# A change to a kernel

A Trainium2 kernel in Tile for eight cores. Each change is traced through the code before it is run; then its result is given, and at the end why.

## The inputs

From the reference program:

~~~python
kernel_name = 'mk_adj_preln_d1_adj_r2_7eca2c'
_drawn_inputs = setup_float32
def setup_float32(seed: int=0):
    np.random.seed(seed)
    _w = jnp.asarray
    def _rec_inputs():
        import jax
        import jax.numpy as jnp
        _gk = jax.random.key(0)
        x = -0.0002928 + 1 * jax.random.normal(jax.random.fold_in(_gk, 1), (8, 1024, 256), jnp.float32)
        _a = jax.random.bernoulli(jax.random.fold_in(_gk, 2), 0.00390625, (1024, 1024))
        _af = _a.astype(jnp.float32)
        adj = _af
        return (x, adj)
    x, adj = _rec_inputs()
    def _L0_gnn_setup():
        import jax, jax.numpy as jnp
        import numpy as np
        B, N, D, H = (4, 1024, 256, 8)
        HD = D // H
        key = jax.random.key(0)
        ks = jax.random.split(key, 10)
        x = jax.random.normal(ks[0], (B, N, D), dtype=jnp.float32)
        adj = (jax.random.uniform(ks[1], (N, N)) < 0.1).astype(jnp.float32)
        s = 1.0 / np.sqrt(D)
        Wq = jax.random.normal(ks[2], (D, D), dtype=jnp.float32) * s
        Wk = jax.random.normal(ks[3], (D, D), dtype=jnp.float32) * s
        Wv = jax.random.normal(ks[4], (D, D), dtype=jnp.float32) * s
        Wo = jax.random.normal(ks[5], (D, D), dtype=jnp.float32) * s
        bq = jnp.zeros((D,), jnp.float32)
        bk = jnp.zeros((D,), jnp.float32)
        bv = jnp.zeros((D,), jnp.float32)
        bo = jnp.zeros((D,), jnp.float32)
        return {'x': x, 'adj': adj, 'Wq': Wq, 'bq': bq, 'Wk': Wk, 'bk': bk, 'Wv': Wv, 'bv': bv, 'Wo': Wo, 'bo': bo}
    _L0_gnn_all = _L0_gnn_setup()
    _L0_gnn_in = {k: v for k, v in _L0_gnn_all.items() if k in ('Wq', 'bq', 'Wk', 'bk', 'Wv', 'bv', 'Wo', 'bo')}
    del _L0_gnn_all
    return {'x': x, 'adj': adj, 'L0_gnn_Wq': _L0_gnn_in['Wq'], 'L0_gnn_bq': _L0_gnn_in['bq'], 'L0_gnn_Wk': _L0_gnn_in['Wk'], 'L0_gnn_bk': _L0_gnn_in['bk'], 'L0_gnn_Wv': _L0_gnn_in['Wv'], 'L0_gnn_bv': _L0_gnn_in['bv'], 'L0_gnn_Wo': _L0_gnn_in['Wo'], 'L0_gnn_bo': _L0_gnn_in['bo']}
def setup_float32(seed=0):
    import zlib
    import numpy as np
    out = dict(_drawn_inputs(seed))
    spreads = {'L0_gnn_bq': (0.0, 0.664),
     'L0_gnn_bk': (0.0, 0.8),
     'L0_gnn_bv': (0.0, 0.1),
     'L0_gnn_bo': (0.0, 0.1)}
    factors = {}
    for name, (base, spread) in spreads.items():
        noise = np.random.default_rng([zlib.crc32(name.encode()), seed]).standard_normal(out[name].shape)
        drawn = base * np.exp(spread * noise) if base else spread * noise
        out[name] = jnp.asarray(drawn.astype(out[name].dtype))
    for name, factor in factors.items():
        out[name] = (out[name] * factor).astype(out[name].dtype)
    return out
def setup_inputs():
    return {k: jnp.asarray(v).astype(jnp.bfloat16) for k, v in setup_float32(0).items()}
~~~

## The kernel

This version passes the check below. Parts that the changes do not touch are left out, as marked.

~~~python
import math
import concourse.bass as bass
import concourse.tile as tile
from concourse import mybir
BF = mybir.dt.bfloat16
F32 = mybir.dt.float32
ACT = mybir.ActivationFunctionType
ALU = mybir.AluOpType
AX = mybir.AxisListType
N, D, H, HD = 1024, 256, 8, 32
NT = 8
EPS = 1e-5
SCALE = 1.0 / math.sqrt(HD)
CHUNKS = [(0, 2), (2, 2), (4, 2), (6, 1), (7, 1)]
# ... lines 15 to 20 stand in the diff
def kernel(tc, ins, outs):
    nc = tc.nc
    out = outs[0]
    with tc.sbuf_pool(name="const", bufs=1) as cp:
        oki, kept = fast(tc, ins, out, cp)
# ... lines 26 to 31 stand in the diff
    engines = {
        mybir.EngineType.PE, mybir.EngineType.DVE, mybir.EngineType.Activation, mybir.EngineType.Pool,
    }
    with (
        tc.sbuf_pool(name="work", bufs=2) as wp,
        tc.sbuf_pool(name="escore", bufs=EBUFS) as ep,
        tc.psum_pool(name="psS", bufs=2) as psS,
        tc.psum_pool(name="psX", bufs=2) as psX,
        tc.psum_pool(name="psA", bufs=1) as psA,
        tc.manual_schedule(engines=engines),
    ):
        xs = cp.tile([128, NT, D], BF, name="xs")
        xv = x[0].rearrange("(p t) d -> p t d", t=NT)
        W = {}
        for nm in ("Wq", "Wk", "Wv", "Wo"):
            W[nm] = cp.tile([128, 2, D], BF, name=nm)
        def loadw(eng, nm):
            eng.dma_start(out=W[nm][:], in_=ins["L0_gnn_" + nm].rearrange("(c p) e -> p c e", p=128))
        adjs = cp.tile([128, NT, N], BF, name="adjs")
        av_ = adj.rearrange("(p t) k -> p t k", t=NT)
        bqk = cp.tile([128, 3, 2], BF, name="bqk")
        bo = cp.tile([128, D], BF, name="bo")
        def loadb(eng, j, nm):
            eng.dma_start(out=bqk[:, j, :], in_=ins["L0_gnn_" + nm].rearrange("(c p) -> p c", p=128))
        nc.sync.dma_start(out=xs[:, 0:1, :], in_=xv[:, 0:1, :])
        nc.scalar.dma_start(out=xs[:, 1:2, :], in_=xv[:, 1:2, :])
# ... lines 58 to 60 left out
        nc.sync.dma_start(out=xs[:, 2:4, :], in_=xv[:, 2:4, :])
        loadw(nc.sync, "Wq")
        loadw(nc.sync, "Wk")
        nc.sync.dma_start(out=xs[:, 4:8, :], in_=xv[:, 4:8, :])
# ... lines 65 to 70 left out
        nc.sync.dma_start(out=bo[:], in_=ins["L0_gnn_bo"][:].partition_broadcast(128))
        ident = cp.tile([128, 128], BF, name="ident")
        onesf = cp.tile([128, 128], BF, name="onesf")
        onesn = cp.tile([128, 128], BF, name="onesn")
        nc.gpsimd.memset(onesf[:], 1.0)
        nc.gpsimd.affine_select(
            out=ident[:], in_=onesf[:], pattern=[[-1, 128]], compare_op=ALU.is_equal,
            fill=0.0, base=0, channel_multiplier=1,
        )
        zeros = cp.tile([128, 256], BF, name="zeros")
        nc.vector.memset(zeros[:], 0.0)
        epst = cp.tile([128, 1], F32, name="epst")
        nc.gpsimd.memset(epst[:], EPS)
        expo = cp.tile([128, 4], F32, name="expo")
        nc.gpsimd.memset(expo[:], -0.5)
        bqk32 = cp.tile([128, 3, 2], F32, name="bqk32")
        V = cp.tile([128, NT, H, VW], BF, name="V")
        nc.gpsimd.memset(V[:, :, :, HD : HD + 1], 1.0)
        nc.gpsimd.memset(onesn[:], 1.0 / N)
        hsum = cp.tile([128, 2, 8], BF, name="hsum")
        nc.gpsimd.memset(hsum[:], 0.0)
        for h in range(H):
            r = 32 * (h % 4)
            nc.gpsimd.memset(hsum[r : r + 32, h // 4, h : h + 1], 1.0)
        hT = cp.tile([128, 2, N], BF, name="hT")
        QT = cp.tile([128, 2, N], BF, name="QT")
        KT = cp.tile([128, 2, N], BF, name="KT")
        st = cp.tile([128, NT, 6], F32, name="st")
        mv = cp.tile([128, NT, 2], F32, name="mv")
        rstd = cp.tile([128, NT], F32, name="rstd")
        hn = cp.tile([128, NT, D], BF, name="hn")
        AT = cp.tile([128, NT, N], BF, name="AT")
        lone = cp.tile([128, NT], F32, name="lone")
# ... lines 104 to 125 stand in the diff
                begun.add(0)
                nc.tensor.matmul(
                    spare[0][:, 272:512], lhsT=zeros[:, 0:128], rhs=zeros[:, 0:240],
# ... lines 129 to 217 stand in the diff
        bndb = cp.tile([8, 1], BF, name="bndb")
        okm = cp.tile([1, 1], F32, name="okm")
        okall = cp.tile([1, 8], F32, name="okall")
        okf = cp.tile([1, 1], F32, name="okf")
        oki = cp.tile([1, 1], mybir.dt.int32, name="oki")
        def guard_sq(i, hg, half):
# ... lines 224 to 268 stand in the diff
                    kt = kt0 + kj
                    nc.tensor.matmul(
# ... lines 271 to 291 stand in the diff
            new = (ci, hg) not in accs
            if (ci, hg) in fresh:
                fresh.remove((ci, hg))
                new = True
            elif new:
                accs[ci, hg] = psA.tile([128, 512], F32, name=f"acc{hg}")
            acc = spare[0] = accs[ci, hg]
            for i in (2 * hp + 1, 2 * hp):
                for kj in range(4 // nt):
                    for q in range(nt):
                        o = q * 4 * VW + i * VW
                        nc.tensor.matmul(
                            acc[:, o : o + VW], lhsT=Es[k][:, i, kj, q * 128 : q * 128 + 128],
# ... lines 305 to 362 stand in the diff
                )
                if flag:
                    inc += cc.remote_dma_broadcast_einops(
                        okall[:], okm[:], remote_sem=cc.sems[0], repeat="R p f -> S p (R f)"
                    )
# ... lines 368 to 503 stand in the diff
    with (
        tc.sbuf_pool(name="fb", bufs=1) as fp,
        tc.sbuf_pool(name="fbw", bufs=1) as fw,
        tc.psum_pool(name="fbS", bufs=1) as fS,
        tc.psum_pool(name="fbX", bufs=1) as fX,
    ):
        mine = fp.tile([128, NT, D], BF, name="fmine")
        Qh = fp.tile([HD, H, N], BF, name="Qh")
        Kh = fp.tile([HD, H, N], BF, name="Kh")
        for h in range(H):
            r = 32 * (h % 4)
            nc.sync.dma_start(out=Qh[:, h, :], in_=QT[r : r + 32, h // 4, :])
            nc.sync.dma_start(out=Kh[:, h, :], in_=KT[r : r + 32, h // 4, :])
        with tc.For_i(0, NT) as t:
            madd = fw.tile([128, NT, 128], F32, name="madd")
            nc.vector.tensor_scalar(
                madd[:], adjs[:, bass.ds(t, 1), :].rearrange("q o (p t) -> q (o t) p", t=NT), 1.0, 1e9,
                ALU.subtract, ALU.mult,
            )
            on = fw.tile([128, D], BF, name="fon")
            for h in range(H):
                S = fS.tile([128, N], F32, name="fS")
                for c in range(2):
                    nc.tensor.matmul(
                        S[:, c * 512 : c * 512 + 512], lhsT=Qh[:, h, bass.ds(t * 128, 128)],
# ... lines 529 to 531 left out
                nc.vector.scalar_tensor_tensor(
                    sm[:], S[:], SCALE, madd[:].rearrange("q t p -> q (t p)"), ALU.mult, ALU.add
# ... lines 534 to 564 left out
        every = fp.tile([128, 8, NT, D], BF, name="fevery")
        with tc.collective(replica_groups=[list(range(8))], shared_outs=[every[:]], sems=1) as cc:
            inc = cc.remote_dma_broadcast_einops(
                every[:], mine[:], remote_sem=cc.sems[0], repeat="R p t d -> S p R t d"
            )
            cc.wait_inc(cc.sems[0], inc, acquire=[every[:]])
        nc.sync.dma_start(out=out.rearrange("r (p t) d -> p r t d", t=NT), in_=every[:])
~~~

## The check

Each version is built for the chip and then run in the instruction-level simulator with its race detector on. The run must end, and the outputs must be finite and agree with the reference within bounds. A version can fail by a data race, a semaphore race, a deadlock, NaN or inf, wrong values, a read of memory that it has not written, or a refusal by the build. The simulator fills memory that was never written with NaN and refuses most reads of bytes that still belong to an earlier tile. Tile gives a tile its slot at its first write; tiles of one tag take their slots in the order in which the code first writes them, while other ready work may be reordered; a deadlock over slots is found when the kernel is built.

## Change 1, to the kernel above

~~~diff
--- before.py
+++ after.py
@@ -15,6 +15,8 @@
 VW = HD + 1
 GROUPS = [(0, 1), (2,), (3,), (4,)]
 EBUFS = 8
+FLAG = 1
+T0 = 6600
 SAFE = 30.0
 def input_shard_spec():
     return {"x": (("core_a", "core_b", "hbm"), None, None)}
@@ -26,6 +28,75 @@
         ok = nc.values_load(oki[:], min_val=0, max_val=1)
         with tc.If(ok == 0):
             fallback(tc, out, *kept)
+class Task:
+    def __init__(self, eng, dur, prio, fn, deps, ring=None, frees=None, fixed=None, flex=False, after=0):
+        self.eng, self.dur, self.prio, self.fn, self.deps = eng, dur, prio, fn, deps
+        self.ring, self.frees, self.fixed, self.flex, self.after = ring, frees, fixed, flex, after
+        self.end = None
+def plan():
+    steps = []
+    for ci, (t0, nt) in enumerate(CHUNKS):
+        kts = range(0, NT, 4 // nt)
+        if ci == 0:
+            steps += [(ci, t0, nt, hg, kt0) for kt0 in kts for hg in range(2)]
+        else:
+            steps += [(ci, t0, nt, hg, kt0) for hg in range(2) for kt0 in kts]
+    ufirst = [2 * next(k for k, s in enumerate(steps) if s[0] == c) for c in range(len(CHUNKS))]
+    return ufirst, 2 * len(steps), steps, None
+def order(tasks):
+    free = {"pe": 400, "act": 2300, "dve": 2200, "pool": 2800, "dma": 0}
+    rings, ring_end, frees_left = [], {}, {}
+    for t in tasks:
+        if t.frees is not None:
+            frees_left[t.frees] = frees_left.get(t.frees, 0) + 1
+    todo, out, last_pe = list(tasks), [], 400
+    def ready(t, eng):
+        r = t.fixed if t.fixed is not None else 0
+        for d in t.deps:
+            if d.end is None:
+                return None
+            same = d.eng == eng
+            r = max(r, d.end + (0 if d.eng == "dma" else 60 if same else 220 if d.eng == "pe" else 160) + t.after)
+        if t.ring is not None and t.ring not in rings and len(rings) >= 2:
+            old = rings[-2]
+            if frees_left[old]:
+                return None
+            r = max(r, ring_end[old] + 160)
+        return r
+    while todo:
+        best = None
+        for t in todo:
+            opts = [(t.eng, t.dur if not isinstance(t.dur, tuple) else t.dur[0])]
+            if isinstance(t.eng, tuple):
+                opts = list(zip(t.eng, t.dur))
+            cand = None
+            for eng, dur in opts:
+                r = ready(t, eng)
+                if r is None:
+                    break
+                s = max(r, free[eng])
+                if cand is None or s + dur < cand[0] + cand[2]:
+                    cand = (s, eng, dur)
+            if cand and (best is None or (cand[0], t.prio) < (best[0], best[3].prio)):
+                best = (*cand, t)
+        s, eng, dur, t = best
+        if eng == "pe":
+            n = int((s - free["pe"] - 150) // 200) if free["pe"] < 60000 else 0
+            if n > 0:
+                out.append((free["pe"], "gap", min(n, 20)))
+        t.eng = eng
+        t.end = s + dur
+        if eng != "dma":
+            free[eng] = t.end
+        if t.ring is not None and t.ring not in rings:
+            rings.append(t.ring)
+        if t.frees is not None:
+            frees_left[t.frees] -= 1
+            ring_end[t.frees] = max(ring_end.get(t.frees, 0), t.end)
+        out.append((s, "task", t))
+        todo.remove(t)
+    out.sort(key=lambda e: e[0])
+    return [(k, t) for _, k, t in out]
 def fast(tc, ins, out, cp):
     nc = tc.nc
     x, adj = ins["x"], ins["adj"]
@@ -104,22 +175,17 @@
         diag = cp.tile([128, NT, 128], BF, name="diag")
         xr = cp.tile([128, NT, D], F32, name="xr")
         Vm = cp.tile([128, H * VW], BF, name="Vm")
-        def stats(t):
-            nc.vector.bn_stats(st[:, t, :], xs[:, t, :])
-        def aggr(t0, t1, eng):
-            sl = slice(t0, t1)
-            for t in range(t0, t1):
-                nc.vector.bn_aggr(mv[:, t, :], st[:, t, :])
-            if eng == "s":
-                nc.scalar.activation(rstd[:, sl], mv[:, sl, 1], ACT.Ln, bias=epst[:])
-                nc.scalar.activation(rstd[:, sl], rstd[:, sl], ACT.Exp, scale=-0.5)
-            else:
-                nc.gpsimd.tensor_scalar(rstd[:, sl], mv[:, sl, 1], EPS, None, ALU.add)
-                nc.gpsimd.tensor_tensor(rstd[:, sl], rstd[:, sl], expo[:, 0 : t1 - t0], ALU.pow)
-        def norm(t):
-            nc.vector.tensor_scalar(
-                hn[:, t, :], xs[:, t, :], mv[:, t, 0:1], rstd[:, t : t + 1], ALU.subtract, ALU.mult
-            )
+        spare = [psA.tile([128, 512], F32, name="acc0")]
+        tasks = []
+        V_, S_, G_, T_ = "dve", "act", "pool", "pe"
+        def add(eng, dur, prio, fn, deps=(), **kw):
+            t = Task(eng, dur, prio, fn, [d for d in deps if d is not None], **kw)
+            tasks.append(t)
+            return t
+        def due(u):
+            return T0 + 920 * u
+        def got(ns):
+            return add("dma", 0, 0, None, fixed=ns)
         def busy(n):
             for _ in range(n):
                 first = not begun
@@ -129,89 +195,177 @@
                     start=first, stop=False, skip_group_check=True,
                 )
         begun = set()
-        pts = {}
-        have_at, have_v = set(), set()
-        def flip(p, t):
-            if t == 2 * p:
-                pts[p] = psX.tile([128, 2, 256], BF, name="pt", tag="x")
+        tens = {}
+        x_in = {0: got(2250), 1: got(2750), 2: got(3250), 3: got(3250)}
+        x_in.update({t: x_in_rest for x_in_rest in [got(4900)] for t in range(4, 8)})
+        wq_in, wk_in, wv_in, wo_in, b_in = got(3700), got(4150), got(6900), got(12100), got(3800)
+        adj_in = {t: d for d, ts in ((got(6500), (0, 1)), (got(8500), (2, 3)), (got(11700), (4, 5, 6, 7))) for t in ts}
+        ident_in = got(2300)
+        def bias32():
+            nc.scalar.copy(bqk32[:, 0:2], bqk[:, 0:2])
+        t_bias = add(S_, 100, due(0) - 1200, bias32, [b_in])
+        t_stats, t_rstd, t_norm, t_h = {}, {}, {}, {}
+        for p in range(4):
+            base = due(4 * p) - (5200 if p == 0 else 6500)
+            def stats(t):
+                nc.vector.bn_stats(st[:, t, :], xs[:, t, :])
+            def aggr(t):
+                nc.vector.bn_aggr(mv[:, t, :], st[:, t, :])
+            def rstd_(p):
+                sl = slice(2 * p, 2 * p + 2)
+                nc.scalar.activation(rstd[:, sl], mv[:, sl, 1], ACT.Ln, bias=epst[:])
+                nc.scalar.activation(rstd[:, sl], rstd[:, sl], ACT.Exp, scale=-0.5)
+            def rstd_pool(p):
+                sl = slice(2 * p, 2 * p + 2)
+                nc.gpsimd.tensor_scalar(rstd[:, sl], mv[:, sl, 1], EPS, None, ALU.add)
+                nc.gpsimd.tensor_tensor(rstd[:, sl], rstd[:, sl], expo[:, 0:2], ALU.pow)
+            def norm(t):
+                nc.vector.tensor_scalar(
+                    hn[:, t, :], xs[:, t, :], mv[:, t, 0:1], rstd[:, t : t + 1], ALU.subtract, ALU.mult
+                )
+            def flip(p, t):
+                if t == 2 * p:
+                    tens["pt", p] = psX.tile([128, 2, 256], BF, name="pt", tag="x")
+                for kc in range(2):
+                    nc.tensor.transpose(
+                        tens["pt", p][:, kc, (t % 2) * 128 : (t % 2) * 128 + 128],
+                        hn[:, t, kc * 128 : kc * 128 + 128], ident[:],
+                    )
+            def relu(p):
+                nc.vector.tensor_scalar_max(hT[:, :, p * 256 : p * 256 + 256], tens.pop(("pt", p))[:], 0.0)
+            ag = []
+            for t in (2 * p, 2 * p + 1):
+                t_stats[t] = add(V_, 335, base, lambda t=t: stats(t), [x_in[t]])
+                ag.append(add(V_, 75, base + 400, lambda t=t: aggr(t), [t_stats[t]]))
+            if p < 2:
+                t_rstd[p] = add(S_, 450, base + 800, lambda p=p: rstd_(p), ag)
+            else:
+                t_rstd[p] = add(G_, 850, base + 800, lambda p=p: rstd_pool(p), ag)
+            fl = []
+            for t in (2 * p, 2 * p + 1):
+                t_norm[t] = add(V_, 256, base + 2200, lambda t=t: norm(t), [t_rstd[p]])
+                fl.append(add(T_, 130, base + 2800, lambda p=p, t=t: flip(p, t), [t_norm[t], ident_in],
+                              ring=(("pt", p))))
+            t_h[p] = add(V_, 331, base + 3200, lambda p=p: relu(p), fl, frees=("pt", p))
+        t_q, t_k, t_v = {}, {}, {}
+        def proj_mm(key, p, nm, hg):
+            if key not in tens:
+                tens[key] = psX.tile([128, 2, 256], F32, name="ps_p", tag="x")
             for kc in range(2):
-                nc.tensor.transpose(
-                    pts[p][:, kc, (t % 2) * 128 : (t % 2) * 128 + 128],
-                    hn[:, t, kc * 128 : kc * 128 + 128], ident[:],
-                )
-        def relu(p):
-            nc.vector.tensor_scalar_max(hT[:, :, p * 256 : p * 256 + 256], pts.pop(p)[:], 0.0)
-        def proj(p, what, eng):
+                nc.tensor.matmul(
+                    tens[key][:, (nm, hg) != key[2], :], lhsT=W[nm][:, kc, hg * 128 : hg * 128 + 128],
+                    rhs=hT[:, kc, p * 256 : p * 256 + 256], start=kc == 0, stop=kc == 1,
+                )
+        def proj_out(key, p, nm, hg, eng):
+            dst, b = (QT, 0) if nm == "Wq" else (KT, 1)
+            src = tens[key][:, (nm, hg) != key[2], :]
             cs = slice(p * 256, p * 256 + 256)
-            ps = psX.tile([128, len(what), 256], F32, name="ps_p", tag="x")
+            if eng == V_:
+                nc.vector.tensor_scalar_add(dst[:, hg, cs], src, bqk32[:, b, hg : hg + 1])
+            else:
+                nc.scalar.activation(dst[:, hg, cs], src, ACT.Identity, bias=bqk32[:, b, hg : hg + 1])
+        def project(p, what, need, engs):
+            key = ("proj", p, what[0])
             for j, (nm, hg) in enumerate(what):
-                for kc in range(2):
-                    nc.tensor.matmul(
-                        ps[:, j, :], lhsT=W[nm][:, kc, hg * 128 : hg * 128 + 128],
-                        rhs=hT[:, kc, cs], start=kc == 0, stop=kc == 1,
-                    )
-            for j, (nm, hg) in enumerate(what):
-                dst, b = (QT, 0) if nm == "Wq" else (KT, 1)
-                if eng[j] == "v":
-                    nc.vector.tensor_scalar_add(dst[:, hg, cs], ps[:, j, :], bqk32[:, b, hg : hg + 1])
-                else:
-                    nc.scalar.activation(dst[:, hg, cs], ps[:, j, :], ACT.Identity, bias=bqk32[:, b, hg : hg + 1])
-        def projv(p):
-            psv = psX.tile([128, 2, D], F32, name="ps_v", tag="x")
-            for j in range(2):
-                t = 2 * p + j
-                for kc in range(2):
-                    nc.tensor.matmul(
-                        psv[:, j, :], lhsT=hT[:, kc, t * 128 : t * 128 + 128], rhs=W["Wv"][:, kc, :],
-                        start=kc == 0, stop=kc == 1,
-                    )
-            have_v.add(p)
+                mm = add(T_, 230, need[j] - 1000, lambda nm=nm, hg=hg: proj_mm(key, p, nm, hg),
+                         [t_h[p], wq_in if nm == "Wq" else wk_in], ring=key)
+                o = add(engs[j], 392 if engs[j] == V_ else 400, need[j] - 500,
+                        lambda nm=nm, hg=hg, e=engs[j]: proj_out(key, p, nm, hg, e), [mm, t_bias], frees=key)
+                (t_q if nm == "Wq" else t_k)[p, hg] = o
+        project(0, (("Wq", 0), ("Wk", 0)), (due(0), due(0)), (V_, S_))
+        project(0, (("Wq", 1), ("Wk", 1)), (due(2), due(2)), (V_, V_))
+        for p in range(1, 4):
+            project(p, (("Wk", 0), ("Wk", 1)), (due(4 * p), due(4 * p + 2)), (V_, V_))
+        ufirst, U, steps, hold = plan()
+        for ci, p in ((1, 1), (2, 2), (3, 3)):
+            project(p, (("Wq", 0), ("Wq", 1)), (due(ufirst[ci]) - 2000, due(ufirst[ci]) - 1000), (V_, V_))
+        def projv_mm(p, j):
+            if j == 0:
+                tens["v", p] = psX.tile([128, 2, D], F32, name="ps_v", tag="x")
+            t = 2 * p + j
+            for kc in range(2):
+                nc.tensor.matmul(
+                    tens["v", p][:, j, :], lhsT=hT[:, kc, t * 128 : t * 128 + 128], rhs=W["Wv"][:, kc, :],
+                    start=kc == 0, stop=kc == 1,
+                )
+        def projv_out(p):
             o = V[:, 2 * p : 2 * p + 2, :, 0:HD].rearrange("p t h d -> p (t h) d")
-            nc.vector.tensor_copy(o, psv[:].rearrange("p t (h d) -> p (t h) d", d=HD))
-        def adj_t(t, half):
-            ks = range(4 * half, 4 * half + 4)
-            pa = psX.tile([128, 4, 128], BF, name="pa", tag="x")
-            for kt in ks:
-                nc.tensor.transpose(pa[:, kt - ks[0], :], adjs[:, t, bass.ds(kt, 128, step=NT)], ident[:])
-            have_at.add((t, half))
-            nc.vector.tensor_copy(AT[:, ks[0] : ks[0] + 4, t * 128 : t * 128 + 128], pa[:])
-        def degree(t0, nt):
-            ps = psX.tile([128, nt], F32, name="ps_deg", tag="x")
-            for j in range(nt):
-                q0 = (t0 + j) * 128
-                for kt in range(NT):
-                    nc.tensor.matmul(
-                        ps[:, j : j + 1], lhsT=AT[:, kt, q0 : q0 + 128], rhs=onesf[:, 0:1],
-                        start=kt == 0, stop=kt == NT - 1,
-                    )
-            nc.vector.tensor_single_scalar(lone[:, t0 : t0 + nt], ps[:], 0.0, ALU.is_equal)
+            nc.vector.tensor_copy(o, tens.pop(("v", p))[:].rearrange("p t (h d) -> p (t h) d", d=HD))
+        for p in range(4):
+            mm = [
+                add(T_, 230, due(4 * p + 5), lambda p=p, j=j: projv_mm(p, j), [t_h[p], wv_in], ring=("v", p))
+                for j in range(2)
+            ]
+            t_v[p] = add(V_, 600, due(4 * p + 6), lambda p=p: projv_out(p), mm, frees=("v", p))
+        t_at, t_diag = {}, {}
+        def adj_mm(t, half):
+            tens["at", t, half] = pa = psX.tile([128, 4, 128], BF, name="pa", tag="x")
+            for j in range(4):
+                nc.tensor.transpose(pa[:, j, :], adjs[:, t, bass.ds(4 * half + j, 128, step=NT)], ident[:])
+        def adj_out(t, half):
+            nc.vector.tensor_copy(
+                AT[:, 4 * half : 4 * half + 4, t * 128 : t * 128 + 128], tens.pop(("at", t, half))[:]
+            )
+        def degree_mm(t):
+            tens["deg", t] = ps = psX.tile([128, 1], F32, name="ps_deg", tag="x")
+            for kt in range(NT):
+                nc.tensor.matmul(
+                    ps[:], lhsT=AT[:, kt, t * 128 : t * 128 + 128], rhs=onesf[:, 0:1],
+                    start=kt == 0, stop=kt == NT - 1,
+                )
+        def degree_out(t):
+            nc.vector.tensor_single_scalar(lone[:, t : t + 1], tens.pop(("deg", t))[:], 0.0, ALU.is_equal)
+        def degree_diag(t):
+            nc.gpsimd.tensor_tensor(
+                diag[:, t, :], ident[:], lone[:, t : t + 1].to_broadcast([128, 128]), ALU.mult
+            )
+        for ci, (t0, nt) in enumerate(CHUNKS):
             for t in range(t0, t0 + nt):
-                nc.gpsimd.tensor_tensor(
-                    diag[:, t, :], ident[:], lone[:, t : t + 1].to_broadcast([128, 128]), ALU.mult
-                )
-        mean_ps = []
-        def mean_v(part):
+                need = due(ufirst[ci] + 1 + (3 if ci == 0 else -2) + 2 * (t - t0))
+                for half in range(2):
+                    mm = add(T_, 260, need - 800, lambda t=t, half=half: adj_mm(t, half), [adj_in[t], ident_in],
+                             ring=("at", t, half))
+                    t_at[t, half] = add(V_, 331, need - 400, lambda t=t, half=half: adj_out(t, half), [mm],
+                                        frees=("at", t, half))
+                need = due(ufirst[ci] + 6)
+                mm = add(T_, 260, need, lambda t=t: degree_mm(t), [t_at[t, 0], t_at[t, 1]], ring=("deg", t))
+                o = add(V_, 75, need + 300, lambda t=t: degree_out(t), [mm], frees=("deg", t))
+                t_diag[t] = add(G_, 300, need + 800, lambda t=t: degree_diag(t), [o])
+        def mean_mm(part):
             if part == 0:
-                mean_ps.append(psX.tile([128, H * VW], F32, name="ps_m", tag="x"))
-            for t in range(4 * part, 4 * part + 4):
-                nc.tensor.matmul(
-                    mean_ps[0][:], lhsT=onesn[:], rhs=V[:, t].rearrange("p h d -> p (h d)"),
+                tens["mean"] = psX.tile([128, H * VW], F32, name="ps_m", tag="x")
+            for t in range(2 * part, 2 * part + 2):
+                nc.tensor.matmul(
+                    tens["mean"][:], lhsT=onesn[:], rhs=V[:, t].rearrange("p h d -> p (h d)"),
                     start=t == 0, stop=t == NT - 1,
                 )
-            if part == 1:
-                nc.vector.tensor_copy(Vm[:], mean_ps[0][:])
+        mm = [
+            add(T_, 240, due(18), lambda part=part: mean_mm(part), [t_v[p] for p in range(4)], ring="mean")
+            for part in range(4)
+        ]
+        t_mean = add(V_, 340, due(19), lambda: nc.vector.tensor_copy(Vm[:], tens.pop("mean")[:]), mm, frees="mean")
         cb = cp.tile([128, D], F32, name="cb")
-        def out_bias():
-            nc.gpsimd.tensor_copy(bqk32[:, 2], bqk[:, 2])
-            bvb = cp.tile([128, 2, 128], BF, name="bvb")
+        bvb = cp.tile([128, 2, 128], BF, name="bvb")
+        bo_in = got(12500)
+        def bvb_():
             for c in range(2):
                 nc.vector.tensor_scalar_mul(bvb[:, c, :], onesf[:], bqk32[:, 2, c : c + 1])
-            psc = psX.tile([128, D], F32, name="psc", tag="x")
+        def cb_mm():
+            tens["cb"] = psX.tile([128, D], F32, name="psc", tag="x")
             for c in range(2):
-                nc.tensor.matmul(psc[:], lhsT=bvb[:, c, :], rhs=W["Wo"][:, c, :], start=c == 0, stop=c == 1)
-            nc.vector.tensor_tensor(cb[:], psc[:], bo[:], ALU.add)
-        def residual(t):
-            nc.gpsimd.tensor_tensor(xr[:, t, :], xs[:, t, :], cb[:], ALU.add)
+                nc.tensor.matmul(tens["cb"][:], lhsT=bvb[:, c, :], rhs=W["Wo"][:, c, :], start=c == 0, stop=c == 1)
+        t1 = add(G_, 130, due(20), lambda: nc.gpsimd.tensor_copy(bqk32[:, 2], bqk[:, 2]), [bo_in])
+        t1 = add(V_, 300, due(21), bvb_, [t1])
+        t1 = add(T_, 230, due(21), cb_mm, [t1, wo_in], ring="cb")
+        t_cb = add(V_, 335, due(22), lambda: nc.vector.tensor_tensor(cb[:], tens.pop("cb")[:], bo[:], ALU.add), [t1],
+                   frees="cb")
+        t_xr = {}
+        for ci, (t0, nt) in enumerate(CHUNKS):
+            for t in range(t0, t0 + nt):
+                t_xr[t] = add(
+                    G_, 640, due(ufirst[ci] + 8 * nt + 6),
+                    lambda t=t: nc.gpsimd.tensor_tensor(xr[:, t, :], xs[:, t, :], cb[:], ALU.add), [t_cb],
+                )
         sqr = cp.tile([128, 2, 2, N], BF, name="sqr")
         nrm = cp.tile([8, 2, 2], F32, name="nrm")
         bnd = cp.tile([8, 2], F32, name="bnd")
@@ -224,45 +378,49 @@
             src = (QT, KT)[i]
             sl = slice(half * 512, half * 512 + 512)
             nc.gpsimd.tensor_tensor(sqr[:, i, hg, sl], src[:, hg, sl], src[:, hg, sl], ALU.mult)
-        def guard_sum(i, half):
-            ps = psX.tile([8, 512], F32, name="ps_g", tag="x")
+        def guard_mm(i, half):
+            tens["g", i, half] = ps = psX.tile([8, 512], F32, name="ps_g", tag="x")
             for hg in range(2):
                 nc.tensor.matmul(
                     ps[:], lhsT=hsum[:, hg, :], rhs=sqr[:, i, hg, half * 512 : half * 512 + 512],
                     start=hg == 0, stop=hg == 1,
                 )
-            nc.vector.reduce_max(nrm[:, i, half : half + 1], ps[:], axis=AX.X)
+        def guard_max(i, half):
+            nc.vector.reduce_max(nrm[:, i, half : half + 1], tens.pop(("g", i, half))[:], axis=AX.X)
         def guard_bound():
             nc.vector.tensor_tensor(bnd[:], nrm[:, :, 0], nrm[:, :, 1], ALU.max)
             nc.vector.tensor_tensor(bndb[:], bnd[:, 0:1], bnd[:, 1:2], ALU.mult)
-            ps = psX.tile([1, 8], F32, name="ps_b", tag="x")
+        def guard_row():
+            tens["gb"] = ps = psX.tile([1, 8], F32, name="ps_b", tag="x")
             nc.tensor.matmul(ps[:], lhsT=bndb[:], rhs=ident[0:8, 0:8], start=True, stop=True)
-            nc.vector.reduce_max(okm[:], ps[:], axis=AX.X)
         def guard_flag():
             nc.vector.tensor_single_scalar(okall[:], okall[:], (SAFE / SCALE) ** 2, ALU.is_le)
             nc.vector.tensor_reduce(okf[:], okall[:], axis=AX.X, op=ALU.min)
             nc.vector.tensor_copy(oki[:], okf[:])
-        steps = []
-        for ci, (t0, nt) in enumerate(CHUNKS):
-            kts = range(0, NT, 4 // nt)
-            if ci == 0:
-                steps += [(ci, t0, nt, hg, kt0) for kt0 in kts for hg in range(2)]
-            else:
-                steps += [(ci, t0, nt, hg, kt0) for hg in range(2) for kt0 in kts]
-        U = 2 * len(steps)
-        ufirst = [2 * next(k for k, s in enumerate(steps) if s[0] == c) for c in range(len(CHUNKS))]
-        left = {}
-        for s in steps:
-            left[s[0], s[3]] = left.get((s[0], s[3]), 0) + 2
-        accs, Es = {}, {}
+        gm = []
+        for i in (1, 0):
+            for half in range(2):
+                need = due(26 if i == 1 else 36) + 3000 * half
+                src = t_k if i == 1 else t_q
+                sq = [
+                    add(G_, 1107, need, lambda i=i, hg=hg, half=half: guard_sq(i, hg, half),
+                        [src[p, hg] for p in (2 * half, 2 * half + 1)])
+                    for hg in range(2)
+                ]
+                mm = add(T_, 450, need + 2500, lambda i=i, half=half: guard_mm(i, half), sq, ring=("g", i, half))
+                gm.append(add(V_, 600, need + 3000, lambda i=i, half=half: guard_max(i, half), [mm],
+                              frees=("g", i, half)))
+        t1 = add(V_, 150, due(44), guard_bound, gm)
+        t1 = add(T_, 60, due(44), guard_row, [t1], ring="gb")
+        t_ok = add(V_, 80, due(44), lambda: nc.vector.reduce_max(okm[:], tens.pop("gb")[:], axis=AX.X), [t1], frees="gb")
+        accs, Es = {(0, 0): spare[0]}, {}
+        fresh = {(0, 0)}
         def scores(u):
             k, hp = divmod(u, 2)
             ci, t0, nt, hg, kt0 = steps[k]
             ktn, nq = 4 // nt, nt * 128
             qs = slice(t0 * 128, t0 * 128 + nq)
-            if hp == 0:
-                Es[k] = ep.tile([128, 4, ktn, nq], BF, name="E")
-            S = psS.tile([128, 2, ktn, nq], F32, name="S", tag="s")
+            tens["S", u] = S = psS.tile([128, 2, ktn, nq], F32, name="S", tag="s")
             for kj in range(ktn):
                 for j in range(2):
                     r = 32 * (hp * 2 + j)
@@ -271,21 +429,24 @@
                         S[:, j, kj, :], lhsT=KT[r : r + 32, hg, kt * 128 : kt * 128 + 128],
                         rhs=QT[r : r + 32, hg, qs], start=True, stop=True, tile_position=(r, 0),
                     )
-            nc.scalar.activation(Es[k][:, 2 * hp : 2 * hp + 2], S[:], ACT.Exp, scale=SCALE)
-        def masked(u):
+        def expo_(u):
             k, hp = divmod(u, 2)
+            ci, t0, nt, hg, kt0 = steps[k]
+            if hp == 0:
+                Es[k] = ep.tile([128, 4, 4 // nt, nt * 128], BF, name="E")
+            nc.scalar.activation(Es[k][:, 2 * hp : 2 * hp + 2], tens.pop(("S", u))[:], ACT.Exp, scale=SCALE)
+        def masked(u, a, b, eng):
+            k = u // 2
             ci, t0, nt, hg, kt0 = steps[k]
             ktn, nq = 4 // nt, nt * 128
             E = Es[k]
             am = AT[:, kt0 : kt0 + ktn, t0 * 128 : t0 * 128 + nq]
-            a, b = 2 * hp, 2 * hp + 2
-            if hp == 0 and u < U - 6:
-                nc.gpsimd.tensor_tensor(E[:, 0], E[:, 0], am, ALU.mult)
-                a = 1
-            nc.vector.tensor_tensor(
-                E[:, a:b], E[:, a:b], am.unsqueeze(1).to_broadcast([128, b - a, ktn, nq]), ALU.mult
-            )
-            return 335 if b - a == 1 else 602
+            if eng == G_:
+                nc.gpsimd.tensor_tensor(E[:, a], E[:, a], am, ALU.mult)
+            else:
+                nc.vector.tensor_tensor(
+                    E[:, a:b], E[:, a:b], am.unsqueeze(1).to_broadcast([128, b - a, ktn, nq]), ALU.mult
+                )
         def attend(u):
             k, hp = divmod(u, 2)
             ci, t0, nt, hg, kt0 = steps[k]
@@ -305,58 +466,85 @@
                             rhs=V[:, kt0 + kj, hg * 4 + i, :], start=new, stop=False, skip_group_check=True,
                         )
                         new = False
-            if hp == 1:
-                Es.pop(k)
-            left[ci, hg] -= 1
-            return left[ci, hg] == 0
-        ons, oTs, mines = {}, {}, {}
-        def finish1(ci, hg):
+        t_exp, t_att, t_fill = {}, {}, {}
+        t_on = {}
+        for u in range(U):
+            k, hp = divmod(u, 2)
+            ci, t0, nt, hg, kt0 = steps[k]
+            kps = sorted({(kt0 + j) // 2 for j in range(4 // nt)})
+            qps = sorted({(t0 + j) // 2 for j in range(nt)})
+            deps = [t_k[p, hg] for p in kps] + [t_q[p, hg] for p in qps]
+            if u >= 2:
+                deps.append(t_exp[u - 2])
+            t_fill[u] = add(T_, 350, due(u) - 900, lambda u=u: scores(u), deps)
+            deps = [t_fill[u]] + ([t_exp[u - 1]] if u else [])
+            if hp == 0 and k >= EBUFS:
+                deps += [t_att[2 * (k - EBUFS)], t_att[2 * (k - EBUFS) + 1]]
+            t_exp[u] = add(S_, 904, due(u), lambda u=u: expo_(u), deps)
+            ats = [t_at[t, h] for t in range(t0, t0 + nt) for h in sorted({(kt0 + j) // 4 for j in range(4 // nt)})]
+            late = 2500 if u < U - 8 else 0
+            if hp == 0:
+                ms = [
+                    add((V_, G_) if u < U - 6 else V_, (335, 1107), due(u + 1) + late,
+                        lambda e=V_, u=u: masked(u, 0, 1, e), [t_exp[u]] + ats, flex=True),
+                    add(V_, 335, due(u + 1) + late, lambda u=u: masked(u, 1, 2, V_), [t_exp[u]] + ats),
+                ]
+            else:
+                ms = [add(V_, 602, due(u + 1) + late, lambda u=u: masked(u, 2, 4, V_), [t_exp[u]] + ats)]
+            vs = [t_v[p] for p in kps]
+            t_att[u] = add(T_, 250, due(u + 2) + 2 * late, lambda u=u: attend(u), ms + vs)
+            t_att[u].acc = (ci, hg)
+        def f1_mm(ci, hg):
             t0, nt = CHUNKS[ci]
-            acc = accs.pop((ci, hg))
             for q in range(nt):
                 nc.tensor.matmul(
-                    acc[:, q * 4 * VW : (q + 1) * 4 * VW], lhsT=diag[:, t0 + q, :],
+                    accs[ci, hg][:, q * 4 * VW : (q + 1) * 4 * VW], lhsT=diag[:, t0 + q, :],
                     rhs=Vm[:, hg * 4 * VW : (hg + 1) * 4 * VW], start=False, stop=True, skip_group_check=True,
                 )
-            a4 = acc[:, 0 : nt * 4 * VW].rearrange("p (q h d) -> p q h d", q=nt, d=VW)
-            rec = wp.tile([128, nt, 4], F32, name="rec")
-            nc.vector.reciprocal(rec[:], a4[:, :, :, HD])
-            on = ons[ci, hg] = wp.tile([128, nt, 4, HD], BF, name=f"on{hg}")
+        def a4(ci, hg):
+            nt = CHUNKS[ci][1]
+            return accs[ci, hg][:, 0 : nt * 4 * VW].rearrange("p (q h d) -> p q h d", q=nt, d=VW)
+        def f1_rec(ci, hg):
+            rec = tens["rec", ci, hg] = wp.tile([128, CHUNKS[ci][1], 4], F32, name="rec")
+            nc.vector.reciprocal(rec[:], a4(ci, hg)[:, :, :, HD])
+        def f1_on(ci, hg):
+            nt = CHUNKS[ci][1]
+            on = tens["on", ci, hg] = wp.tile([128, nt, 4, HD], BF, name=f"on{hg}")
             nc.vector.tensor_tensor(
-                on[:], a4[:, :, :, 0:HD], rec[:].unsqueeze(3).to_broadcast([128, nt, 4, HD]), ALU.mult
+                on[:], a4(ci, hg)[:, :, :, 0:HD],
+                tens.pop(("rec", ci, hg))[:].unsqueeze(3).to_broadcast([128, nt, 4, HD]), ALU.mult,
             )
-        def finish2(ci, hg):
-            t0, nt = CHUNKS[ci]
-            on = ons.pop((ci, hg))
-            pt = psX.tile([128, nt * 128], BF, name="ptO", tag="x")
+        def f2_mm(ci, hg):
+            nt = CHUNKS[ci][1]
+            on = tens.pop(("on", ci, hg))
+            pt = tens["ptO", ci, hg] = psX.tile([128, nt * 128], BF, name="ptO", tag="x")
             for q in range(nt):
                 nc.tensor.transpose(
                     pt[:, q * 128 : q * 128 + 128], on[:, q].rearrange("p h d -> p (h d)"), ident[:]
                 )
-            oT = oTs[ci, hg] = wp.tile([128, nt * 128], BF, name=f"oT{hg}")
-            nc.vector.tensor_copy(oT[:], pt[:])
+        def f2_out(ci, hg):
+            oT = tens["oT", ci, hg] = wp.tile([128, CHUNKS[ci][1] * 128], BF, name=f"oT{hg}")
+            nc.vector.tensor_copy(oT[:], tens.pop(("ptO", ci, hg))[:])
         group_of = {ci: g for g, cs in enumerate(GROUPS) for ci in cs}
-        def finish3(ci, q):
-            t0, nt = CHUNKS[ci]
+        mines = {}
+        def f3_mm(ci, q):
+            tens["po", ci, q] = po = psX.tile([128, D], F32, name="po", tag="x")
+            for hg in range(2):
+                nc.tensor.matmul(
+                    po[:], lhsT=tens["oT", ci, hg][:, q * 128 : q * 128 + 128], rhs=W["Wo"][:, hg, :],
+                    start=hg == 0, stop=hg == 1,
+                )
+        def f3_out(ci, q):
+            t = CHUNKS[ci][0] + q
             g = group_of[ci]
             g0 = CHUNKS[GROUPS[g][0]][0]
-            gn = sum(CHUNKS[c][1] for c in GROUPS[g])
-            if g not in mines:
-                mines[g] = cp.tile([128, gn, D], BF, name=f"mine{g}")
-            po = psX.tile([128, D], F32, name="po", tag="x")
-            for hg in range(2):
-                nc.tensor.matmul(
-                    po[:], lhsT=oTs[ci, hg][:, q * 128 : q * 128 + 128], rhs=W["Wo"][:, hg, :],
-                    start=hg == 0, stop=hg == 1,
-                )
-            t = t0 + q
-            nc.vector.tensor_tensor(mines[g][:, t - g0, :], po[:], xr[:, t, :], ALU.add)
+            nc.vector.tensor_tensor(mines[g][:, t - g0, :], tens.pop(("po", ci, q))[:], xr[:, t, :], ALU.add)
         def share(g):
             g0 = CHUNKS[GROUPS[g][0]][0]
             mine = mines[g]
             gn = mine.shape[1]
             every = cp.tile([128, 8, gn, D], BF, name=f"every{g}")
-            flag = [okall[:]] if g == 0 else []
+            flag = [okall[:]] if g == FLAG else []
             with tc.collective(replica_groups=[list(range(8))], shared_outs=[every[:]] + flag, sems=1) as cc:
                 inc = cc.remote_dma_broadcast_einops(
                     every[:], mine[:], remote_sem=cc.sems[0], repeat="R p t d -> S p R t d"
@@ -368,136 +556,48 @@
                 cc.wait_inc(cc.sems[0], inc, acquire=[every[:]] + flag)
             ov = out.rearrange("r (p t) d -> p r t d", t=NT)
             nc.sync.dma_start(out=ov[:, :, g0 : g0 + gn, :], in_=every[:])
-        spare = [psA.tile([128, 512], F32, name="acc0")]
-        accs[0, 0] = spare[0]
-        fresh = {(0, 0)}
-        busy(18)
-        stats(0)
-        stats(1)
-        aggr(0, 2, "s")
-        nc.scalar.copy(bqk32[:, 0:2], bqk[:, 0:2])
-        stats(2)
-        stats(3)
-        for t in (0, 1):
-            norm(t)
-            flip(0, t)
-        aggr(2, 4, "s")
-        busy(2)
-        stats(4)
-        relu(0)
-        stats(5)
-        proj(0, (("Wq", 0), ("Wk", 0)), "vs")
-        queue = []
-        def at(slot, due, pe, dve, f, *a):
-            queue.append((slot, due, pe, dve, f, a))
-        kk = (("Wk", 0), ("Wk", 1))
-        qq = (("Wq", 0), ("Wq", 1))
-        at(0, 1, 850, 660, proj, 0, (("Wq", 1), ("Wk", 1)), "vv")
-        at(0, 9, 0, 510, lambda: (norm(2), norm(3)))
-        at(1, 9, 430, 330, lambda: (flip(1, 2), flip(1, 3), relu(1)))
-        at(1, 9, 0, 900, lambda: (stats(6), stats(7), aggr(4, 8, "p")))
-        at(2, 3, 850, 660, proj, 1, kk, "vv")
-        at(3, 9, 0, 510, lambda: (norm(4), norm(5)))
-        at(3, 9, 430, 330, lambda: (flip(2, 4), flip(2, 5), relu(2)))
-        at(4, 9, 430, 330, adj_t, 0, 0)
-        at(4, 9, 430, 330, adj_t, 0, 1)
-        at(5, 7, 850, 660, proj, 2, kk, "vv")
-        at(6, 9, 430, 330, adj_t, 1, 0)
-        at(6, 9, 430, 330, adj_t, 1, 1)
-        at(7, 9, 0, 510, lambda: (norm(6), norm(7)))
-        at(8, 11, 430, 330, lambda: (flip(3, 6), flip(3, 7), relu(3)))
-        at(9, 11, 850, 660, proj, 3, kk, "vv")
-        for p in range(4):
-            at(10 + p, 99, 850, 600, projv, p)
-        at(12, 15, 850, 660, proj, 1, qq, "vv")
-        at(16, 99, 430, 330, adj_t, 2, 0)
-        at(16, 99, 430, 330, adj_t, 2, 1)
-        at(17, 20, 450, 80, degree, 0, 2)
-        at(17, 99, 430, 330, adj_t, 3, 0)
-        at(17, 99, 430, 330, adj_t, 3, 1)
-        for j in range(2):
-            at(18, 20, 850, 300 * j, mean_v, j)
-        at(20, 99, 430, 500, out_bias)
-        for t in range(0, 2):
-            at(21, 99, 0, 0, residual, t)
-        for p in (2, 3):
-            at(22, ufirst[p] - 1, 850, 660, proj, p, qq, "vv")
-        for hg in range(2):
-            for half in range(2):
-                at(23, 99, 0, 0, guard_sq, 1, hg, half)
-        at(24, 99, 450, 80, degree, 2, 2)
-        for ci in range(2, len(CHUNKS)):
-            t0, nt = CHUNKS[ci]
-            s0 = ufirst[ci]
-            for t in range(t0, t0 + nt):
-                for half in range(2):
-                    at(s0 - 5 * nt, s0 + 1, 430, 330, adj_t, t, half)
-            at(s0, s0 + 6, 230 * nt, 80, degree, t0, nt)
-        for t in range(2, 8):
-            at(28 + 3 * t, 99, 0, 0, residual, t)
-        for hg in range(2):
-            for half in range(2):
-                at(26 + 2 * hg + half, 99, 0, 0, guard_sq, 0, hg, half)
-        for half in range(2):
-            at(28 + half, 99, 850, 540, guard_sum, 1, half)
-            at(31 + half, 99, 850, 540, guard_sum, 0, half)
-        at(34, 99, 50, 300, guard_bound)
-        queue.sort(key=lambda e: e[0])
-        todo = []
-        masks, attends = [], []
-        shared = set()
-        u = 0
-        while u < U or masks or attends or queue or todo:
-            if u < U:
-                scores(u)
-                masks.append(u)
-            pe, dve = 500, 900
-            first = True
-            if u >= U:
-                pe = dve = 10**9
-            for src in (todo, queue):
-                while src and (
-                    (src[0][0] <= u and (first or (pe >= src[0][2] and dve >= src[0][3])))
-                    or any(e[1] <= u for e in src)
-                ):
-                    _, _, p, d, f, a = src.pop(0)
-                    f(*a)
-                    pe -= p
-                    dve -= d
-                    first = False
-            while masks and (masks[0] <= u - 2 or u >= U):
-                _, t0, nt, _, _ = steps[masks[0] // 2]
-                if not all((t, h) in have_at for t in range(t0, t0 + nt) for h in range(2)):
-                    break
-                cost = 335 if masks[0] % 2 == 0 else 602
-                if dve < cost // 2 and u - masks[0] < 2 * EBUFS - 4:
-                    break
-                j = masks.pop(0)
-                dve -= masked(j)
-                attends.append((u + 2, j))
-            while attends and (attends[0][0] <= u or u >= U):
-                if max(steps[attends[0][1] // 2][4] + 1, 1) // 2 not in have_v:
-                    break
-                if pe < 120 and u - attends[0][1] < 2 * EBUFS - 3:
-                    break
-                _, j = attends.pop(0)
-                pe -= 250
-                if attend(j):
-                    ci, hg = steps[j // 2][0], steps[j // 2][3]
-                    finish1(ci, hg)
-                    dve -= 450
-                    todo.append((u + 3, 999, 210, 200, finish2, (ci, hg)))
-                    if hg == 1:
-                        for q in range(CHUNKS[ci][1]):
-                            todo.append((u + 5, 999, 430, 335, finish3, (ci, q)))
-                        g = group_of[ci]
-                        if ci == GROUPS[g][-1]:
-                            todo.append((u + 7, 999, 0, 0, share, (g,)))
-                            if g == 0:
-                                todo.append((u + 12, 999, 0, 230, guard_flag, ()))
-            if u < U - 1 and pe > 0:
-                busy(min(2, max(0, (pe + 150) // 200)))
-            u += 1
+        ready = {}
+        for ci, (t0, nt) in enumerate(CHUNKS):
+            g = group_of[ci]
+            if g not in mines:
+                mines[g] = cp.tile([128, sum(CHUNKS[c][1] for c in GROUPS[g]), D], BF, name=f"mine{g}")
+            last = ufirst[ci] + 16 // (2 // nt) - 1
+            need = due(last + 4) + (2500 if ci < len(CHUNKS) - 1 else -3000)
+            t_o = []
+            for hg in range(2):
+                mine_att = [t for t in t_att.values() if t.acc == (ci, hg)]
+                m = add(T_, 60 * nt + 50, need, lambda ci=ci, hg=hg: f1_mm(ci, hg),
+                        mine_att + [t_mean] + [t_diag[t] for t in range(t0, t0 + nt)])
+                r = add(V_, 110 * nt, need, lambda ci=ci, hg=hg: f1_rec(ci, hg), [m])
+                on = add(V_, 170 * nt, need, lambda ci=ci, hg=hg: f1_on(ci, hg), [r])
+                t_on[ci, hg] = on
+                f = add(T_, 60 * nt + 50, need, lambda ci=ci, hg=hg: f2_mm(ci, hg), [on, ident_in], ring=("ptO", ci, hg))
+                t_o.append(add(V_, 70 + 130 * nt, need, lambda ci=ci, hg=hg: f2_out(ci, hg), [f],
+                               frees=("ptO", ci, hg)))
+            outs_ = []
+            for q in range(nt):
+                m = add(T_, 230, need, lambda ci=ci, q=q: f3_mm(ci, q), t_o + [wo_in], ring=("po", ci, q))
+                outs_.append(add(V_, 335, need, lambda ci=ci, q=q: f3_out(ci, q), [m, t_xr[t0 + q]],
+                                 frees=("po", ci, q)))
+            ready.setdefault(g, []).extend(outs_ if g < len(GROUPS) - 1 else t_o)
+            if ci == GROUPS[g][-1]:
+                sh = add(G_, 1100, need, lambda g=g: share(g), ready[g] + ([t_ok] if g == FLAG else []))
+                if g == FLAG:
+                    add(V_, 230, due(U - 6), guard_flag, [sh], after=6000)
+        for t in t_att.values():
+            ci, hg = t.acc
+            if ci and (ci - 1, hg) in t_on:
+                t.deps.append(t_on[ci - 1, hg])
+        gap_at = 0
+        busy(1)
+        for kind, t in order(tasks):
+            if kind == "gap":
+                busy(t)
+            elif t.fn:
+                if t.flex:
+                    t.fn(t.eng)
+                else:
+                    t.fn()
     return oki, (adjs, QT, KT, V, xr, W["Wo"], ident)
 def fallback(tc, out, adjs, QT, KT, V, xr, Wo, ident):
     nc = tc.nc
~~~

### Trace

1. The diff in order.
 - Constants `FLAG = 1`, `T0 = 6600`.
 - `Task`, `plan`, `order`: a build-time list scheduler over pe, act, dve, pool and dma, returning tasks sorted by modelled start.
 - stats to `residual` become tasks: `st`, `mv`, `rstd`, `hn`, `hT`, `QT`, `KT`, `V`, `AT`, `diag`, `Vm`, `cb`, `xr`, and psX tag "x" (2 slots) through `ring`/`frees`.
 - Guard split into mm, max, row and bound tasks.
 - `scores` split from `expo_`; `E` is now created in `expo_`; `masked` takes heads and an engine.
 - `attend` no longer pops `Es` or counts `left`.
 - finish1 to finish3 split (`rec`, `on`, `ptO`, `oT`, `po`); the `mine{g}` tiles are created in the final loop; the flag travels with group 1.
 - The hand loop is replaced by calling `t.fn` in the order `order` returns.

2. How much does that order decide? The calls run in list order under `manual_schedule`, and Tile derives dependencies from the order in which accesses are traced. A producer must therefore be called before its consumer. `order` guarantees this only for declared `deps`, since `out.sort(key=lambda e: e[0])` sorts on start and a dependent starts after `d.end`. Every real producer therefore needs a declared edge.

3. Sizes. `plan` gives 8 steps for each nt=2 chunk (4 kt0 values by 2 hg) and 4 for each nt=1 chunk: 24 + 8 = 32 steps, U = 64, `ufirst` = [0, 16, 32, 48, 56]. The old loop gave the same numbers.

4. psX slots: can a third tile open while two are live? `ready` takes `old = rings[-2]`, returns None while `frees_left[old]` is nonzero, then waits for `ring_end[old] + 160`. In a ring of two projections, both matmuls share `t_h[p]` and the weights arrive at fixed times, so an opened ring can always close. In the mean ring all four parts share the `t_v` dependencies; equal start and priority keep list order, so part 0 creates the tile. `flip(p, 2p)` likewise precedes `flip(p, 2p+1)`, because norm 2p is chosen first. No cycle of slots appears.

5. Projection bank. `ps_p` is [128, 2, 256] F32, 2048 bytes, one bank. The second half's `start=kc == 0` clears written bits over the bank, but the Trainium skill's PSUM page says bits are cleared and data kept. The first half's kc 0 and 1 run together inside one call, so its sum is complete. The index `(nm, hg) != key[2]` is a Python bool used as 0 or 1: False for the first entry, True for the second.

6. psS and E. `scores(u)` depends on `t_exp[u - 2]`, matching two S slots. `expo_` for k=8, hp=0 depends on `t_att[0]` and `t_att[1]`, and each attend depends on its masks, so all of E 0's users are called before E 8 is first written. For k=31 the edges are `t_att[46]` and `t_att[47]`. Masks carry `ats`, attends carry `vs`. The slots hold.

7. Accumulators, one slot per tag. Can acc0 of chunk 1 start while chunk 0's is still read? The loop `t.deps.append(t_on[ci - 1, hg])` puts every chunk 1 attend after `f1_on`, the last reader. `spare[0]` moves at each attend, and the attend that makes a new acc0 also takes spare, so `busy` never writes a replaced tile. Its columns 272:512 lie above the last used column 263, and its only `start` is the first `busy(1)`, before any attend.

8. Guard. `t_ok` depends on the row matmul, bound and four maxima, and `share(1)` lists `t_ok`, so `okm` exists. `guard_flag` depends on `[sh]`, so `okall` is acquired first.

9. Final loop, group by group. g=0: `ready[0]` collects `outs_` of chunks 0 and 1, four f3_out tasks writing `mine0`, all before `share(0)`. g=1 and g=2 also use `outs_`. For g=3, `ready.setdefault(g, []).extend(outs_ if g < len(GROUPS) - 1 else t_o)`: 3 < 3 is false, so `share(3)` depends only on the two `f2_out` tasks. Those write `oT0` and `oT1`, not `mine3`. Question: does the modelled time still place `share(3)` after `f3_out(4, 0)`?

10. Let X be the end of the later f2_out of chunk 4.
 - f3_mm: depends on `t_o` across engines, start at least X + 160, 230 long, ending no earlier than X + 390.
 - f3_out: PE to DVE adds 220, so start at least X + 610.
 - share(3): DVE to pool adds 160, so start X + 160 if pool is free.
 The share sorts about 450 ns earlier unless pool is occupied past X + 610.

11. Could pool be occupied then? Its candidates late in the run are `share(2)` and flexible masks; those stop at u < 58, so u=56 is the last. Guard squares, diag and xr have inputs ready far earlier, and the scheduler takes the earliest possible start. `share(2)` follows chunk 3's outs: after `t_on[3, 1]` the chain f2_mm 110, f2_out 200, f3_mm 230, f3_out 335 plus handoffs is near 1.8 us, then 1100 on pool. Chunk 4's X comes after exp of u=63, its 602 mask, attend, f1_mm, rec, on, f2_mm and f2_out: nearly 3 us beyond the last exp. Chunk 3's last exp is eight units (about 7.3 us) before that. DVE contention may delay chunk 3's finish by a few units, yet `share(2)` still ends before X. Pool is free.

12. Consequence: `share(3)` is called first, with `mine = mines[3]`. That tile was made by `cp.tile([128, ... D], BF, name="mine3")`, and its only writer is `f3_out(4, 0)`, not yet called. `cc.remote_dma_broadcast_einops(every[:], mine[:], ...)` thus reads 128 x 256 bf16 that nothing has written. Tracing the read first records no read-after-write edge, and the later `f3_out` can only be ordered after the read. No other line writes those bytes earlier.

13. Forecast. The psX, E and accumulator reuse all close on declared edges. The missing edge from the last f3_out to the last share is met on the single emitted order: a read of a tile before its first write. If the build lets it through, NaN from unwritten memory would be broadcast to `out`; a refusal by the builder is a smaller possibility. The remaining doubt is the modelled pool occupancy in step 11.

Verdict before the run: it reads memory that it has not written, or goes out of bounds (chance of passing: 10 in 100).

### Result

The version read memory that it had not written, or went out of bounds.

~~~text
concourse.bass_interp.WorkerFailure: Worker process crashed during simulation: 1 (exit code 1), 2 (exit code 1), 3 (exit code 1), 4 (exit code 1), 5 (exit code 1), 7 (exit code 1)
Worker 1 raised RuntimeError: Attempt to read data for sbuf tensor mine3_189 (id: 48) accessed memory that's uninitialized
(The other workers' errors are in this exception's `raised`, and on stderr.)
~~~

## Trying a fix

Steps 9 to 12 found it: the message's "mine3_189" is the SBUF tile `mines[3]`, read by worker 1 when `share(3)` was called before its only writer, `f3_out(4, 0)`. The last group needs `outs_` as its dependencies, like groups 0 to 2.

~~~diff
--- before.py
+++ after.py
@@ -580,5 +580,5 @@
                 outs_.append(add(V_, 335, need, lambda ci=ci, q=q: f3_out(ci, q), [m, t_xr[t0 + q]],
                                  frees=("po", ci, q)))
-            ready.setdefault(g, []).extend(outs_ if g < len(GROUPS) - 1 else t_o)
+            ready.setdefault(g, []).extend(outs_)
             if ci == GROUPS[g][-1]:
                 sh = add(G_, 1100, need, lambda g=g: share(g), ready[g] + ([t_ok] if g == FLAG else []))
~~~

With `outs_` declared, `share(3)` starts after `f3_out(4, 0)` ends, so the sorted list writes `mine3` before the broadcast reads it, and Tile records the edge. No tile, slot or byte is added, and the new edge cannot form a cycle, since nothing in `outs_` waits for a share. The other declared edges cover their producers. What remains is a second fault hidden by the early crash, such as a race around the flag's move to group 1. Chance of passing: 88 in 100.

The patched version passed the check.

The run confirms that `share(3)` had lacked the edge; it was not run on a chip. The patch cures the fault and gives up only an invalid overlap of send and write. The forecast's "The other declared edges cover their producers" is too wide: `flip`, `projv_mm` and `mean_mm` use a tile that a sibling call creates, and only list order puts that call first. That order does not hang on the modelled durations: the siblings of `projv_mm` and `mean_mm` have equal dependencies and priorities, and so have the two norms ahead of each pair of `flip` calls, so each tie goes to the first in the list.

## Why change 1 failed

The emitted call order is the program: `order` sorts by modelled start, so, apart from ties that list order settles, only declared edges keep a writer ahead of its reader. Before the change, `todo` was a queue popped from its front, and each group's last `finish3` was appended before `share`.

A chip would be harmed too, by the code's order (not run): nothing makes the send wait for a later write, so stale bytes go to every core and into `out`.

The trace in hindsight. The forecast was right. Steps 9, 10 and 12 decided it and hold. Step 2's "Every real producer therefore needs a declared edge" is too strict: as step 4 shows, list order also settles ties between sibling tasks. The result settles the doubt of step 11 as far as it matters: the share did come before the write; the pool occupancy there was a rough estimate, not a computed schedule. Step 12's words on how the dependency would be recorded rest on Tile's tracing rather than on the message. Step 13's guess of NaN broadcast to `out` was conditional and was not reached, since the read itself was refused. The patched version passed with the one edge added, which bears out step 13's remark that the missing edge was this one.

To carry over. When a hand-ordered kernel is turned into tasks sorted by modelled time, check for each task that its dependencies lead, directly or through other tasks, to the writers of all the bytes it reads, above all where one list is swapped for an earlier one in a special case such as the last group.
